# A change to a kernel

A Trainium2 kernel in raw Bass. Each change is traced through the code before it is run; then its result is given, and at the end why.

## The reference

~~~python
import numpy as np
import jax
import jax.numpy as jnp
def _softmax(x, axis=-1):
    return jax.nn.softmax(x, axis=axis)
def _gelu(x):
    return jax.nn.gelu(x, approximate=True)
def _silu(x):
    return jax.nn.silu(x)
def _sigmoid(x):
    return jax.nn.sigmoid(x)
def _layernorm(x, axis=-1, eps=1e-05):
    m = jnp.mean(x, axis=axis, keepdims=True)
    v = jnp.var(x, axis=axis, keepdims=True)
    return (x - m) / jnp.sqrt(v + eps)
def _scatter_add(tgt, idx, src, axis=0):
    return tgt.at[idx].add(src)
def _segment_sum(src, seg, n):
    return jax.ops.segment_sum(src, seg, n)
kernel_name = 'mk_seq_preln_d1_jaxref_r8_162375'
def setup_inputs(seed: int=0):
    np.random.seed(seed)
    _w = jnp.asarray
    def _L0_attn_setup():
        import math
        import jax, jax.numpy as jnp
        import numpy as np
        D_MODEL = 128
        N_HEADS = 16
        D_K = D_MODEL // N_HEADS
        D_C = 32
        B, S = (2, 256)
        key = jax.random.key(seed)
        ks = jax.random.split(key, 7)
        sd = lambda fan_in: 1.0 / math.sqrt(fan_in)
        return {'x': jax.random.normal(ks[0], (B, S, D_MODEL), dtype=jnp.float32), 'W_dq': jax.random.uniform(ks[1], (D_MODEL, D_C), minval=-sd(D_MODEL), maxval=sd(D_MODEL), dtype=jnp.float32), 'W_uq': jax.random.uniform(ks[2], (D_C, N_HEADS * D_K), minval=-sd(D_C), maxval=sd(D_C), dtype=jnp.float32), 'W_dkv': jax.random.uniform(ks[3], (D_MODEL, D_C), minval=-sd(D_MODEL), maxval=sd(D_MODEL), dtype=jnp.float32), 'W_uk': jax.random.uniform(ks[4], (D_C, N_HEADS * D_K), minval=-sd(D_C), maxval=sd(D_C), dtype=jnp.float32), 'W_uv': jax.random.uniform(ks[5], (D_C, N_HEADS * D_K), minval=-sd(D_C), maxval=sd(D_C), dtype=jnp.float32), 'W_o': jax.random.uniform(ks[6], (N_HEADS * D_K, D_MODEL), minval=-sd(N_HEADS * D_K), maxval=sd(N_HEADS * D_K), dtype=jnp.float32)}
    _L0_attn_in = _L0_attn_setup()
    def _L0_ffn_setup():
        import jax, jax.numpy as jnp
        import numpy as np
        B, S, D = (4, 256, 128)
        O = 128
        E = 8
        K = 2
        key = jax.random.key(seed)
        k1, k2, k3, k4, k5 = jax.random.split(key, 5)
        scale = 1.0 / np.sqrt(D)
        x = jax.random.normal(k1, (B, S, D), dtype=jnp.float32)
        We = jax.random.uniform(k2, (E, D, O), dtype=jnp.float32, minval=-scale, maxval=scale)
        be = jax.random.uniform(k3, (E, O), dtype=jnp.float32, minval=-scale, maxval=scale)
        Wg = jax.random.uniform(k4, (D, E), dtype=jnp.float32, minval=-scale, maxval=scale)
        bg = jax.random.uniform(k5, (E,), dtype=jnp.float32, minval=-scale, maxval=scale)
        return {'x': x, 'We': We, 'be': be, 'Wg': Wg, 'bg': bg}
    _L0_ffn_in = _L0_ffn_setup()
    _d = {'L0_attn_x': _L0_attn_in['x'], 'L0_attn_W_dq': _L0_attn_in['W_dq'], 'L0_attn_W_uq': _L0_attn_in['W_uq'], 'L0_attn_W_dkv': _L0_attn_in['W_dkv'], 'L0_attn_W_uk': _L0_attn_in['W_uk'], 'L0_attn_W_uv': _L0_attn_in['W_uv'], 'L0_attn_W_o': _L0_attn_in['W_o'], 'L0_ffn_We': _L0_ffn_in['We'], 'L0_ffn_be': _L0_ffn_in['be'], 'L0_ffn_Wg': _L0_ffn_in['Wg'], 'L0_ffn_bg': _L0_ffn_in['bg']}
    _x0 = _d['L0_attn_x']
    _d['L0_attn_x'] = jax.random.normal(jax.random.fold_in(jax.random.key(seed), 1), (4, 512, 128), dtype=_x0.dtype)
    del _x0
    return _d
def reference(L0_attn_x, L0_attn_W_dq, L0_attn_W_uq, L0_attn_W_dkv, L0_attn_W_uk, L0_attn_W_uv, L0_attn_W_o, L0_ffn_We, L0_ffn_be, L0_ffn_Wg, L0_ffn_bg):
    def _L0_attn_ref(x, W_dq, W_uq, W_dkv, W_uk, W_uv, W_o):
        import math
        import jax, jax.numpy as jnp
        import numpy as np
        D_MODEL = 128
        N_HEADS = 16
        D_K = D_MODEL // N_HEADS
        D_C = 32
        B, S = (2, 256)
        Bx, Sx, _ = x.shape
        c_q = x @ W_dq
        Q = (c_q @ W_uq).reshape(Bx, Sx, N_HEADS, D_K)
        c_kv = x @ W_dkv
        K = (c_kv @ W_uk).reshape(Bx, Sx, N_HEADS, D_K)
        V = (c_kv @ W_uv).reshape(Bx, Sx, N_HEADS, D_K)
        scores = jnp.einsum('bqhd,bkhd->bhqk', Q, K) / math.sqrt(D_K)
        causal = jnp.tril(jnp.ones((Sx, Sx), dtype=bool))
        scores = jnp.where(causal, scores, -jnp.inf)
        attn = jax.nn.softmax(scores, axis=-1)
        out = jnp.einsum('bhqk,bkhd->bqhd', attn, V).reshape(Bx, Sx, N_HEADS * D_K)
        return out @ W_o
    def _L0_ffn_ref(x, We, be, Wg, bg):
        import jax, jax.numpy as jnp
        import numpy as np
        B, S, D = (4, 256, 128)
        O = 128
        E = 8
        K = 2
        b, s, d = x.shape
        x_flat = x.reshape(-1, d)
        gates = jax.nn.softmax(x_flat @ Wg + bg, axis=-1)
        topk_gates, topk_idx = jax.lax.top_k(gates, K)
        topk_gates = topk_gates / jnp.sum(topk_gates, axis=1, keepdims=True)
        expert_out = jnp.einsum('nd,edo->neo', x_flat, We) + be
        selected = jnp.take_along_axis(expert_out, topk_idx[:, :, None], axis=1)
        out = jnp.sum(selected * topk_gates[:, :, None], axis=1)
        return out.reshape(b, s, -1)
    x = L0_attn_x
    x = x + _L0_attn_ref(_layernorm(x, axis=-1), L0_attn_W_dq, L0_attn_W_uq, L0_attn_W_dkv, L0_attn_W_uk, L0_attn_W_uv, L0_attn_W_o)
    x = x + _L0_ffn_ref(_layernorm(x, axis=-1), L0_ffn_We, L0_ffn_be, L0_ffn_Wg, L0_ffn_bg)
    return x
_drawn_inputs = setup_inputs
def setup_inputs(seed=0):
    import zlib
    import numpy as np
    out = dict(_drawn_inputs(seed))
    spreads = {}
    factors = {'L0_attn_W_dq': 3.379, 'L0_attn_W_uq': 2.894, 'L0_attn_W_uk': 2.817}
    for name, (base, spread) in spreads.items():
        noise = np.random.default_rng([zlib.crc32(name.encode()), seed]).standard_normal(out[name].shape)
        drawn = base * np.exp(spread * noise) if base else spread * noise
        out[name] = jnp.asarray(drawn.astype(out[name].dtype))
    for name, factor in factors.items():
        out[name] = (out[name] * factor).astype(out[name].dtype)
    return out
~~~

## The kernel

This version passes the check below. Parts that the changes do not touch are left out, as marked.

~~~python
from contextlib import ExitStack
import concourse.bass as bass
from concourse import mybir
F32 = mybir.dt.float32
BF16 = mybir.dt.bfloat16
U32 = mybir.dt.uint32
ALU = mybir.AluOpType
ACT = mybir.ActivationFunctionType
AX = mybir.AxisListType
P = 128
SUB = 64
EPS = 1e-5
BIG = 1e30
PARTS = ((0, 0), (0, 1), (1, 0), (0, 2), (2, 0), (1, 1))
AT_XT, AT_C, AT_Q, AT_K, AT_V = 0, 2, 4, 6, 8
AT_OT0, AT_OT1, AT_ONT, AT_Y, AT_X2T, AT_LOG, AT_GT, AT_BIAS = 1, 3, 5, 7, 12, 14, 18, 20
AT_MOE, AT_LN1 = 1, 20
def fill_plan(SUBS, bank):
    plan = []
    for c in range(SUBS, 0, -1):
        m = min(4, bank // (SUB * c))
        m = 4 if m == 3 else m
        m = 2 if m == 2 else m
        for j in range(0, 4, m):
            plan.append((c, j, m))
    return plan
def build(nc, x, W_dq, W_uq, W_dkv, W_uk, W_uv, W_o, We, be, Wg, bg, out):
    B, S, D = x.shape
    C = W_dq.shape[1]
    NE, _, DO = We.shape
    H = 16
    DK = D // H
    T = S // P
    I = S // SUB
    NP = H // 2
    NU = 2 * B
    SCALE = float(DK) ** -0.5
    FILLS = fill_plan(I, S)
    NF = len(FILLS)
    NMF = NF + 1
    NDMA = len(PARTS) * 2 + 1
    with ExitStack() as ctx:
        def sb(name, shape, dt):
            return ctx.enter_context(nc.sbuf_tensor(name, shape, dt))
        def pb(name):
            return ctx.enter_context(nc.psum_tensor(name, [P, 512], F32))
        def sem(name):
            return ctx.enter_context(nc.semaphore(name))
        QS = sb("QS", [P, 2, H, S], BF16)
        KS = sb("KS", [P, 2, H, S], BF16)
        VB = sb("VB", [P, 2, I, NP, 32], F32)
        PR = sb("PR", [P, 2, 4, S], F32)
        X = sb("X", [P, B, T, D], F32)
        TOK = sb("TOK", [P, B, T, D], F32)
        FT = sb("FT", [P, B, T, P], F32)
        CT = sb("CT", [2 * C, B, S], F32)
        OT = sb("OT", [P, B, 2, S], F32)
        PT1 = sb("PT1", [P, 2, 2, S], BF16)
        PT2 = sb("PT2", [P, 2, 2, S], BF16)
        PT3 = sb("PT3", [P, 2, 2, S], BF16)
        RES = sb("RES", [P, 2, 2, S], F32)
        MX = sb("MX", [P, 2, 4, I], F32)
        SH = sb("SH", [4 * I, 2, 2, P], BF16)
        Wd = sb("Wd", [P, 2 * C], F32)
        Wu = sb("Wu", [2 * C, 2, P], F32)
        WP = sb("WP", [2 * C, P], F32)
        Wo = sb("Wo", [P, D], F32)
        WE = sb("WE", [P, NE, DO], F32)
        BE = sb("BE", [NE, DO], F32)
        WG = sb("WG", [P, NE], F32)
        BG = sb("BG", [P, NE], F32)
        ident = sb("ident", [P, P], F32)
        QM = sb("QM", [SUB, S], BF16)
        KM = sb("KM", [SUB, S], BF16)
        ZR = sb("ZR", [P, S], BF16)
        ON = sb("ON", [P, S], BF16)
        mhalf = sb("mhalf", [P, T], F32)
        iota8 = sb("iota8", [P, NE], F32)
        ST6 = sb("ST6", [P, 2, B, T, 6], F32)
        MV = sb("MV", [P, 2, B, T, 2], F32)
        VE = sb("VE", [P, 2, B, T], F32)
        RS = sb("RS", [P, 2, B, T], F32)
        RL = sb("RL", [P, B, 2, 16, 2], F32)
        LG = sb("LG", [P, B, T, NE], F32)
        TOP = sb("TOP", [P, B, T, 8], F32)
        TIX = sb("TIX", [P, B, T, 8], U32)
        TIF = sb("TIF", [P, B, T, 2], F32)
        DF = sb("DF", [P, B, T], F32)
        E1 = sb("E1", [P, B, T], F32)
        DEN = sb("DEN", [P, B, T], F32)
        G12 = sb("G12", [P, B, 2, T], F32)
        OH = sb("OH", [P, B, 2, T, NE], F32)
        GW = sb("GW", [P, B, 2, T, NE], F32)
        G = sb("G", [P, B, T, NE], F32)
        GT = sb("GT", [NE, B, S], F32)
        PROD = sb("PROD", [P, 2, NE, DO], F32)
# ... lines 97 to 99 left out
        SM = [pb("SM0"), pb("SM1")]
        SA = [pb("SA0"), pb("SA1")]
        PV = pb("PV")
        MA = pb("MA")
        MB = pb("MB")
        ME = pb("ME")
# ... lines 106 to 108 left out
        s_const = sem("constants_made")
        s_on1 = sem("one_rows_made")
        s_vz = sem("value_zeros_made")
        s_vone = sem("value_ones_made")
        s_pad = sem("pad_rows_in")
        s_mask = sem("mask_rows_made")
        s_st = [sem("ln1_stats"), sem("ln2_stats")]
        s_mv = [sem("ln1_meanvar"), sem("ln2_meanvar")]
        s_ve = [sem("ln1_var_eps"), sem("ln2_var_eps")]
# ... lines 118 to 123 left out
        s_pp = [sem("q_in_psum"), sem("k_in_psum")]
        s_p1 = [sem("q_part1"), sem("k_part1")]
        s_r = [sem("q_rest"), sem("k_rest")]
# ... lines 127 to 161 left out
        s_me = [sem("experts_lo_weighted"), sem("experts_hi_weighted")]
# ... lines 163 to 166 left out
        def stacked(b):
            return 16 * NDMA * (b // 2 + 1)
        @block.sync
        def _(sp):
            for b in range(B):
                sp.dma_start(X[:, b, :, :], x[b].rearrange("(t p) d -> p t d", p=P)).then_inc(s_x[b], 16)
                if b == 0:
                    sp.dma_start(Wd[:, 0:C], W_dq).then_inc(s_w, 16)
                    sp.dma_start(Wd[:, C:2 * C], W_dkv).then_inc(s_w, 16)
                    sp.dma_start(Wu[0:C, 0, :], W_uq).then_inc(s_w, 16)
                    sp.dma_start(Wu[C:2 * C, 0, :], W_uk).then_inc(s_w, 16)
                    sp.dma_start(Wu[C:2 * C, 1, :], W_uv).then_inc(s_w, 16)
            sp.wait_ge(s_on1, 1)
            for par in range(2):
                sp.dma_start(QS[120:128, par, :, :], ZR[:, :]).then_inc(s_pad, 16)
                sp.dma_start(KS[112:120, par, :, :], ON[:, :]).then_inc(s_pad, 16)
                sp.dma_start(KS[120:128, par, :, :], ZR[:, :]).then_inc(s_pad, 16)
            def stack(b):
                if b >= 2:
                    sp.wait_ge(s_saf, NF * 2 * (b - 1))
                sp.dma_start(QS[112:120, b % 2, :, :], ZR[:, :]).then_inc(s_qs[b % 2], 16)
                for level in range(3):
                    for o in range(2):
                        sp.wait_ge((s_p1, s_p2, s_p3)[level][o], b + 1)
                        src = (PT1, PT2, PT3)[level][:, b % 2, o, :]
                        for n, pair in enumerate(PARTS):
                            if pair[o] == level:
                                r = 64 + 8 * n
                                sp.dma_start((QS, KS)[o][r:r + 8, b % 2, :, :], src).then_inc(s_qs[b % 2], 16)
            def shift_rows(u):
                sp.wait_ge(s_smr, NMF * (u + 1))
                g = u % 2
                for part in range(2):
                    for s in range(2):
                        h = NP * s + 4 * g
                        sp.dma_start(QS[112 + part:113 + part, (u // 2) % 2, h:h + 4, :], SH[:, u % 2, part, SUB * s:SUB * s + SUB]).then_inc(s_sh[u % 2], 16)
            def store(b):
                for t in range(T):
                    sp.wait_ge(s_o, T * b + t + 1)
                    sp.dma_start(out[b, t * P:(t + 1) * P, :], TOK[:, b, t, :]).then_inc(s_store, 16)
            stack(0)
            for u in range(-1, NU):
                b = u // 2
                if u % 2 == 0 and b + 1 < B:
                    stack(b + 1)
# ... lines 212 to 215 left out
            store(B - 1)
            sp.wait_ge(s_store, 16 * B * T)
        @block.gpsimd
        def _(pool):
            pool.memset(ZR[:, :], 0.0).then_inc(s_const, 1)
            pool.memset(ON[:, :], 0.0).then_inc(s_const, 1)
            pool.memset(ident[:, :], 0.0).then_inc(s_const, 1)
            pool.memset(mhalf[:, :], -0.5).then_inc(s_const, 1)
            pool.wait_ge(s_const, 4)
            pool.memset(ON[0:32, :], 1.0).then_inc(s_on1, 1)
            pool.wait_ge(s_on1, 1)
            pool.affine_select(out=ident[:, :], in_=ident[:, :], compare_op=ALU.not_equal, fill=1.0, base=0,
                               pattern=[[-1, P]], channel_multiplier=1).then_inc(s_const, 1)
            pool.wait_ge(s_const, 5)
            pool.affine_select(out=QM[:, :], in_=ZR[0:SUB, :], compare_op=ALU.not_equal, fill=1.0, base=0,
                               pattern=[[0, I], [-1, SUB]], channel_multiplier=1).then_inc(s_const, 1)
            pool.affine_select(out=KM[:, :], in_=ZR[0:SUB, :], compare_op=ALU.is_ge, fill=-BIG, base=0,
                               pattern=[[0, I], [-1, SUB]], channel_multiplier=1).then_inc(s_const, 1)
            pool.wait_ge(s_const, 7)
            pool.iota(iota8[:, :], pattern=[[1, NE]], base=0, channel_multiplier=0,
                      allow_small_or_imprecise_dtypes=True).then_inc(s_const, 1)
            def rstd(k, b):
                pool.wait_ge(s_ve[k], b + 1)
                pool.tensor_tensor(RS[:, k, b, :], VE[:, k, b, :], mhalf[:, :], ALU.pow).then_inc(s_rs[k], 1)
            def third_parts(b):
                for o in range(2):
                    pool.wait_ge(s_p2[o], b + 1)
                    if b >= 2:
                        pool.wait_ge(s_qs[b % 2], stacked(b - 2))
                    pool.tensor_tensor(PT3[:, b % 2, o, :], RES[:, b % 2, o, :], PT2[:, b % 2, o, :],
                                       ALU.subtract).then_inc(s_p3[o], 1)
            def expert_sums(b, t):
                n = T * b + t
                pr = PROD[:, n % 2, :, :]
                pool.wait_ge(s_me[0], n + 1)
                pool.wait_ge(s_me[1], n + 1)
                pool.tensor_tensor(SUM4[:, :, :], pr[:, 0:4, :], pr[:, 4:8, :], ALU.add).then_inc(s_sum, 1)
                pool.wait_ge(s_sum, 3 * n + 1)
# ... lines 254 to 285 left out
        def _(pe):
            def xT(b):
                pe.wait_ge(s_const, 5)
                pe.wait_ge(s_ln[0], T * (b + 1))
                if b >= 1:
                    pe.wait_ge(s_v, 2 * b)
                for t in range(T):
                    last = pe.transpose(MA[:, t * P:(t + 1) * P], TOK[:, b, t, :], ident[:, :])
                last.then_inc(s_xtp, 1)
            def down(b):
                pe.wait_ge(s_w, 16 * 10)
                pe.wait_ge(s_xt, b + 1)
                pe.matmul(MA[0:2 * C, :], Wd[:, :], FT[:, b, :, :].rearrange("p t n -> p (t n)"),
                          start=True, stop=True).then_inc(s_cp, 1)
            def up(b, o):
                pe.wait_ge(s_c, b + 1)
                if o == 1:
                    pe.wait_ge(s_r[0], b + 1)
                pe.wait_ge(s_wp, 1)
                pe.matmul(MA[:, :], WP[C * o:C * o + C, :], CT[C * o:C * o + C, b, :], start=True, stop=True).then_inc(s_pp[o], 1)
            def values(b):
                pe.wait_ge(s_r[1], b + 1)
                w = Wu[C:2 * C, 1, :].rearrange("k (p s e) -> k s p e", s=2, e=DK)
                for i in range(I):
                    for s in range(2):
                        last = pe.matmul(MA[SUB * s:SUB * s + SUB, SUB * i:SUB * i + SUB],
                                         CT[C:2 * C, b, SUB * i:SUB * i + SUB], w[:, s], start=True, stop=True)
                last.then_inc(s_vp, 1)
            def max_fill(u, n):
                b, g, F = u // 2, u % 2, NMF * u + n
                if n == 0 and g == 0:
                    pe.wait_ge(s_qs[b % 2], stacked(b))
                    pe.wait_ge(s_mask, 2 * (b % 2 + 1))
                    pe.wait_ge(s_pad, 96)
                if F >= 2:
                    pe.wait_ge(s_smr, F - 1)
                c, j0, m = FILLS[n]
                i, bank = c - 1, SM[F % 2]
                for j in range(m):
                    for rows in ((64, 128), (0, 128)):
                        k0, k1 = (0, SUB * i) if rows[0] else (SUB * i, SUB * c)
                        if k0 == k1:
                            continue
                        for s in range(2):
                            h = NP * s + 4 * g + j0 + j
                            last = pe.matmul(bank[SUB * s:SUB * s + SUB, SUB * c * j + k0:SUB * c * j + k1],
                                             QS[rows[0]:rows[1], b % 2, h, SUB * i:SUB * c],
                                             KS[rows[0]:rows[1], b % 2, h, k0:k1], start=True, stop=True)
                last.then_inc(s_smf, 1)
            def max_turn(u):
                F = NMF * u + NF
                pe.wait_ge(s_smr, F)
                pe.transpose(SM[F % 2][0:4 * I, 0:P], MX[:, u % 2, :, :].rearrange("p j i -> p (j i)"),
                             ident[:, :]).then_inc(s_smf, 1)
            def att_fill(u, n):
                b, g, F = u // 2, u % 2, NF * u + n
                if n == 0:
                    pe.wait_ge(s_sh[u % 2], 64 * (u // 2 + 1))
                if F >= 2:
                    pe.wait_ge(s_exp, F - 1)
                c, j0, m = FILLS[n]
                i, bank = I - c, SA[F % 2]
                for j in range(m):
                    for rows in ((0, 128), (64, 128)):
                        q0, q1 = (0, SUB) if not rows[0] else (SUB, SUB * c)
                        if q0 == q1:
                            continue
                        for s in range(2):
                            h = NP * s + 4 * g + j0 + j
                            last = pe.matmul(bank[SUB * s:SUB * s + SUB, SUB * c * j + q0:SUB * c * j + q1],
                                             KS[rows[0]:rows[1], b % 2, h, SUB * i:SUB * i + SUB],
                                             QS[rows[0]:rows[1], b % 2, h, SUB * i + q0:SUB * i + q1],
                                             start=True, stop=True)
                last.then_inc(s_saf, 1)
            def pv(u, i):
                b, g = u // 2, u % 2
                done = sum(1 for c, _, _ in FILLS if I - c <= i)
                pe.wait_ge(s_exp, NF * u + done)
                if i == 0:
                    pe.wait_ge(s_v, 2 * (b + 1))
                    pe.wait_ge(s_vone, 2)
                    if u >= 1:
                        pe.wait_ge(s_ot, u)
                for j in range(4):
                    last = pe.matmul(PV[32 * j:32 * j + 32, SUB * i:S], VB[:, b % 2, i, 4 * g + j, :],
                                     PR[:, i % 2, j, 0:S - SUB * i], start=(i == 0), stop=(i == I - 1))
                last.then_inc(s_pv, 1)
            def oT(b, half):
                pe.wait_ge(s_ot, 2 * b + 2)
                if half:
                    pe.wait_ge(s_on, 2 * b + 1)
                elif b >= 1:
                    pe.wait_ge(s_me[1], T * b)
                for tt in range(2):
                    t = 2 * half + tt
                    for g in range(2):
                        last = pe.transpose(MB[:, (2 * tt + g) * P:(2 * tt + g + 1) * P],
                                            OT[:, b, g, t * P:(t + 1) * P], ident[:, :])
                last.then_inc(s_otp, 1)
            def onT(b):
                pe.wait_ge(s_on, 2 * b + 2)
                for t in range(T):
                    last = pe.transpose(MB[:, t * P:(t + 1) * P], TOK[:, b, t, :], ident[:, :])
                last.then_inc(s_ontp, 1)
            def y(b):
                if b == 0:
                    pe.wait_ge(s_w, 16 * 10)
                pe.wait_ge(s_ont, b + 1)
                for t in range(T):
                    last = pe.matmul(MB[:, t * D:(t + 1) * D], FT[:, b, t, :], Wo[:, :], start=True, stop=True)
                last.then_inc(s_yp, 1)
            def x2T(b):
                pe.wait_ge(s_ln[1], T * (b + 1))
                for t in range(T):
                    last = pe.transpose(MB[:, t * P:(t + 1) * P], TOK[:, b, t, :], ident[:, :])
                last.then_inc(s_x2tp, 1)
            def logits(b):
                pe.wait_ge(s_x2t, b + 1)
                for t in range(T):
                    last = pe.matmul(MB[:, t * NE:(t + 1) * NE], FT[:, b, t, :], WG[:, :], start=True, stop=True)
                last.then_inc(s_lgp, 1)
            def gT(b):
                pe.wait_ge(s_g, b + 1)
                for t in range(T):
                    last = pe.transpose(MB[0:NE, t * P:(t + 1) * P], G[:, b, t, :], ident[:, :])
                last.then_inc(s_gtp, 1)
            def bias(b):
                pe.wait_ge(s_gt, b + 1)
                for t in range(T):
                    last = pe.matmul(MB[:, t * DO:(t + 1) * DO], GT[:, b, t * P:(t + 1) * P], BE[:, :],
                                     start=True, stop=True)
                last.then_inc(s_bp, 1)
            def experts(b, k):
                t, half = k // 2, k % 2
                n = T * b + t
                if half == 0 and n >= 1:
                    pe.wait_ge(s_me[0], n)
                if half == 1:
                    if t == 0:
                        pe.wait_ge(s_xb, b + 1)
                    else:
                        pe.wait_ge(s_me[1], n)
                pe.matmul((ME, MB)[half][:, :], FT[:, b, t, :],
                          WE[:, 4 * half:4 * half + 4, :].rearrange("p e n -> p (e n)"),
                          start=True, stop=True).then_inc(s_mep[half], 1)
            xT(0)
            down(0)
            up(0, 0)
            up(0, 1)
            values(0)
            for u in range(-1, NU):
                b = u // 2
                for n in range(NF):
                    if u >= 0:
                        att_fill(u, n)
                    if u + 1 < NU:
                        max_fill(u + 1, n)
                    if u >= 0 and n >= 1 and FILLS[n][0] != FILLS[n - 1][0]:
                        pv(u, I - FILLS[n - 1][0])
                    if u % 2 == 0 and b + 1 < B:
                        if n == AT_XT:
                            xT(b + 1)
# ... lines 448 to 452 left out
                            up(b + 1, 1)
                        if n == AT_V:
                            values(b + 1)
                    if u % 2 == 0 and b >= 1:
                        if n == AT_OT0:
                            oT(b - 1, 0)
                        if n == AT_OT1:
# ... lines 460 to 471 left out
                            bias(b - 1)
                    if u % 2 == 1 and b >= 1 and n % 2 == AT_MOE % 2 and n // 2 < 2 * T:
                        experts(b - 1, n // 2)
                if u >= 0:
                    pv(u, I - 1)
                if u + 1 < NU:
                    max_turn(u + 1)
            b = B - 1
            oT(b, 0)
            oT(b, 1)
            onT(b)
# ... lines 483 to 490 left out
        def _(act):
# ... lines 492 to 496 left out
            def copy_xT(b):
                act.wait_ge(s_xtp, b + 1)
                act.copy(FT[:, b, :, :].rearrange("p t n -> p (t n)"), MA[:, :]).then_inc(s_xt, 1)
            def copy_c(b):
                act.wait_ge(s_cp, b + 1)
                act.copy(CT[:, b, :], MA[0:2 * C, :]).then_inc(s_c, 1)
            def part1(b, o):
                act.wait_ge(s_pp[o], b + 1)
                if b >= 2:
                    act.wait_ge(s_qs[b % 2], stacked(b - 2))
                act.copy(PT1[:, b % 2, o, :], MA[:, :]).then_inc(s_p1[o], 1)
            def copy_v(b):
                act.wait_ge(s_vp, b + 1)
                act.wait_ge(s_vone, 2)
                if b >= 2:
                    act.wait_ge(s_pv, I * 2 * (b - 1))
                for s in range(2):
                    act.copy(VB[SUB * s:SUB * s + SUB, b % 2, :, :, DK * s:DK * s + DK],
                             MA[SUB * s:SUB * s + SUB, :].rearrange("k (i p e) -> k i p e", i=I, e=DK)
                             ).then_inc(s_v, 1)
            def shift_high(u):
                F = NMF * u + NF
                act.wait_ge(s_smf, F + 1)
                if u >= 2:
                    act.wait_ge(s_sh[u % 2], 64 * (u // 2))
                act.mul(SH[:, u % 2, 0, :], SM[F % 2][0:4 * I, 0:P], -1.0).then_inc(s_hi, 1)
            def exp(u, n):
                F = NF * u + n
                c, j0, m = FILLS[n]
                i = I - c
                act.wait_ge(s_saf, F + 1)
                if I * u + i >= 2:
                    act.wait_ge(s_pv, I * u + i - 1)
                act.activation(PR[:, i % 2, j0:j0 + m, 0:SUB * c],
                               SA[F % 2][:, 0:m * SUB * c].rearrange("p (j w) -> p j w", j=m),
                               ACT.Exp, scale=SCALE).then_inc(s_exp, 1)
            def copy_pv(u):
                act.wait_ge(s_pv, I * (u + 1))
                act.copy(OT[:, u // 2, u % 2, :], PV[:, :]).then_inc(s_ot, 1)
            def copy_onT(b):
                act.wait_ge(s_ontp, b + 1)
                act.copy(FT[:, b, :, :].rearrange("p t n -> p (t n)"), MB[:, :]).then_inc(s_ont, 1)
            def copy_x2T(b):
                act.wait_ge(s_x2tp, b + 1)
                act.copy(FT[:, b, :, :].rearrange("p t n -> p (t n)"), MB[:, :]).then_inc(s_x2t, 1)
            def top_exp(b):
                act.wait_ge(s_df, b + 1)
                act.activation(E1[:, b, :], DF[:, b, :], ACT.Exp).then_inc(s_e1, 1)
            def copy_gT(b):
                act.wait_ge(s_gtp, b + 1)
                act.copy(GT[:, b, :], MB[0:NE, :]).then_inc(s_gt, 1)
            def weigh_hi(b, t):
                n = T * b + t
                act.wait_ge(s_mep[1], n + 1)
                act.wait_ge(s_g, b + 1)
                if n >= 2:
                    act.wait_ge(s_o, n - 1)
                for e in range(4):
                    last = act.activation(PROD[:, n % 2, 4 + e, :], MB[:, e * DO:(e + 1) * DO], ACT.Copy,
                                          scale=G[:, b, t, 4 + e:5 + e])
                last.then_inc(s_me[1], 1)
            act.wait_ge(s_w, 16 * 10)
            act.copy(WP[:, :].rearrange("k (e s p) -> k p s e", s=2, p=NP),
# ... lines 560 to 562 left out
            part1(0, 0)
            part1(0, 1)
            copy_v(0)
            for u in range(-1, NU):
                b = u // 2
                for n in range(NF):
                    if u >= 0:
                        exp(u, n)
                    if u % 2 == 0 and b + 1 < B:
                        if n == AT_XT:
                            copy_xT(b + 1)
# ... lines 574 to 578 left out
                            part1(b + 1, 1)
                        if n == AT_V:
                            copy_v(b + 1)
                    if u % 2 == 0 and b >= 1:
                        if n == AT_ONT:
                            copy_onT(b - 1)
                        if n == AT_X2T:
                            copy_x2T(b - 1)
                        if n == AT_LOG + 2:
                            top_exp(b - 1)
                        if n == AT_GT:
                            copy_gT(b - 1)
                    if u % 2 == 1 and b >= 1 and n % 4 == 3 and n // 4 < T:
                        weigh_hi(b - 1, n // 4)
                if u >= 0:
                    copy_pv(u)
                if u + 1 < NU:
                    shift_high(u + 1)
            b = B - 1
            copy_onT(b)
            copy_x2T(b)
            top_exp(b)
# ... lines 601 to 604 left out
        def _(dve):
            def norm(k, b):
                for t in range(T):
                    dve.bn_stats(ST6[:, k, b, t, :], X[:, b, t, :]).then_inc(s_st[k], 1)
                dve.wait_ge(s_st[k], T * (b + 1))
                for t in range(T):
                    dve.bn_aggr(MV[:, k, b, t, :], ST6[:, k, b, t, :]).then_inc(s_mv[k], 1)
                dve.wait_ge(s_mv[k], T * (b + 1))
                dve.tensor_scalar(VE[:, k, b, :], MV[:, k, b, :, 1], EPS, None, ALU.add).then_inc(s_ve[k], 1)
            def norm_out(k, b):
                dve.wait_ge(s_rs[k], b + 1)
                for t in range(T):
                    dve.tensor_scalar(TOK[:, b, t, :], X[:, b, t, :], MV[:, k, b, t, 0:1],
                                      RS[:, k, b, t:t + 1], ALU.subtract, ALU.mult).then_inc(s_ln[k], 1)
            def mask_rows(par):
                dve.wait_ge(s_const, 7)
                for o in range(2):
                    dve.tensor_copy((QS, KS)[o][0:SUB, par, :, :],
                                    (QM, KM)[o][:, :].unsqueeze(1).to_broadcast([SUB, H, S])).then_inc(s_mask, 1)
            def rest(b, o):
                dve.wait_ge(s_p1[o], b + 1)
                if b >= 2:
                    dve.wait_ge(s_qs[b % 2], stacked(b - 2))
                dve.tensor_tensor(RES[:, b % 2, o, :], MA[:, :], PT1[:, b % 2, o, :],
                                  ALU.subtract).then_inc(s_r[o], 1)
                dve.wait_ge(s_r[o], b + 1)
                dve.tensor_copy(PT2[:, b % 2, o, :], RES[:, b % 2, o, :]).then_inc(s_p2[o], 1)
            def maxima(u, n):
                F = NMF * u + n
                c, j0, m = FILLS[n]
                dve.wait_ge(s_smf, F + 1)
                if n == 0 and u >= 2:
                    dve.wait_ge(s_smf, NMF * (u - 1))
                dve.tensor_reduce(MX[:, u % 2, j0:j0 + m, c - 1],
                                  SM[F % 2][:, 0:m * SUB * c].rearrange("p (j w) -> p j w", j=m),
                                  AX.X, ALU.max).then_inc(s_smr, 1)
            def shift_low(u):
                F = NMF * u + NF
                dve.wait_ge(s_hi, u + 1)
                dve.scalar_tensor_tensor(out=SH[:, u % 2, 1, :], in0=SM[F % 2][0:4 * I, 0:P], scalar=-1.0,
                                         in1=SH[:, u % 2, 0, :], op0=ALU.mult, op1=ALU.subtract
                                         ).then_inc(s_smr, 1)
            def normalise(b, half):
                k = 2 * b + half
                dve.wait_ge(s_otp, k + 1)
                o = MB[:, :].rearrange("p (a c) -> p a c", c=32)
                dve.reciprocal(RL[:, b, half, :, :], o[:, :, 2 * DK:2 * DK + 2]).then_inc(s_rl, 1)
                dve.wait_ge(s_rl, k + 1)
                dve.tensor_tensor(
                    TOK[:, b, 2 * half:2 * half + 2, :].rearrange("p t (a s e) -> p (t a) s e", s=2, e=DK),
                    o[:, :, 0:2 * DK].rearrange("p a (s e) -> p a s e", s=2),
                    RL[:, b, half, :, :].unsqueeze(3).to_broadcast([P, 16, 2, DK]), ALU.mult).then_inc(s_on, 1)
            def residual(b):
                dve.wait_ge(s_yp, b + 1)
                xb = X[:, b, :, :].rearrange("p t d -> p (t d)")
                dve.tensor_tensor(xb, MB[:, :], xb, ALU.add).then_inc(s_x1, 1)
                dve.wait_ge(s_x1, b + 1)
            def router(b):
# ... lines 663 to 665 left out
                dve.tensor_tensor(LG[:, b, :, :], MB[:, 0:T * NE].rearrange("p (t e) -> p t e", t=T),
                                  BG[:, :].unsqueeze(1).to_broadcast([P, T, NE]), ALU.add).then_inc(s_lg, 1)
                dve.wait_ge(s_lg, b + 1)
                for t in range(T):
# ... lines 670 to 673 left out
                    dve.max_index(TIX[:, b, t, :], TOP[:, b, t, :], LG[:, b, t, :]).then_inc(s_tix, 1)
                dve.wait_ge(s_tix, T * (b + 1))
                dve.tensor_copy(TIF[:, b, :, :], TIX[:, b, :, 0:2]).then_inc(s_gate, 1)
                dve.wait_ge(s_const, 8)
                dve.wait_ge(s_gate, 8 * b + 1)
                for k in range(2):
                    dve.tensor_tensor(OH[:, b, k, :, :], iota8[:, :].unsqueeze(1).to_broadcast([P, T, NE]),
# ... lines 681 to 696 left out
            def add_bias(b):
                dve.wait_ge(s_bp, b + 1)
                xb = X[:, b, :, :].rearrange("p t d -> p (t d)")
                dve.tensor_tensor(xb, MB[:, :], xb, ALU.add).then_inc(s_xb, 1)
            def weigh_lo(b, t):
                n = T * b + t
                dve.wait_ge(s_mep[0], n + 1)
                dve.wait_ge(s_g, b + 1)
                if n >= 2:
                    dve.wait_ge(s_o, n - 1)
                dve.tensor_tensor(PROD[:, n % 2, 0:4, :], ME[:, :].rearrange("p (e o) -> p e o", e=4),
                                  G[:, b, t, 0:4].unsqueeze(2).to_broadcast([P, 4, DO]),
                                  ALU.mult).then_inc(s_me[0], 1)
            dve.wait_ge(s_x[0], 16)
            norm(0, 0)
            norm_out(0, 0)
            mask_rows(0)
            rest(0, 0)
            rest(0, 1)
            mask_rows(1)
            for u in range(-1, NU):
                b = u // 2
                for n in range(NF):
                    if u + 1 < NU:
                        maxima(u + 1, n)
                    if u % 2 == 0 and b + 1 < B:
                        if n == AT_Q:
                            rest(b + 1, 0)
                        if n == AT_K:
                            rest(b + 1, 1)
                    if u % 2 == 0 and b >= 1:
                        if n == AT_OT0:
                            normalise(b - 1, 0)
                        if n == AT_OT1:
# ... lines 731 to 763 left out
_INS = ["L0_attn_x", "L0_attn_W_dq", "L0_attn_W_uq", "L0_attn_W_dkv", "L0_attn_W_uk", "L0_attn_W_uv",
        "L0_attn_W_o", "L0_ffn_We", "L0_ffn_be", "L0_ffn_Wg", "L0_ffn_bg"]
def kernel(**inputs):
# ... lines 767 to 772 left out
    for name in _INS:
        a = _np.ascontiguousarray(inputs[name])
        arrays[f"in_{name}_dram"] = a
        args.append(nc.dram_tensor(f"in_{name}_dram", a.shape, _mybir.dt.from_np(a.dtype), kind="ExternalInput").ap())
    shape = inputs["L0_attn_x"].shape
    args.append(nc.dram_tensor("out_0_dram", shape, _mybir.dt.float32, kind="ExternalOutput").ap())
# ... lines 779 to 782 left out
~~~

## The check

Each version is built for the chip and then run in the instruction-level simulator with its race detector on. The run must end, and the outputs must be finite and agree with the reference within bounds. A version can fail by a data race, a semaphore race, a deadlock, NaN or inf, wrong values, a read of memory that it has not written, or a refusal by the build. The simulator fills memory that was never written with NaN and refuses most reads of bytes that still belong to an earlier tile.

## Change 1, to the kernel above

~~~diff
--- before.py
+++ after.py
@@ -12,8 +12,9 @@
 EPS = 1e-5
 BIG = 1e30
 PARTS = ((0, 0), (0, 1), (1, 0), (0, 2), (2, 0), (1, 1))
-AT_XT, AT_C, AT_Q, AT_K, AT_V = 0, 2, 4, 6, 8
-AT_OT0, AT_OT1, AT_ONT, AT_Y, AT_X2T, AT_LOG, AT_GT, AT_BIAS = 1, 3, 5, 7, 12, 14, 18, 20
+AT_XT, AT_C, AT_Q, AT_K, AT_V = 0, 1, 3, 4, 6
+LAG = 6
+AT_OT0, AT_OT1, AT_ONT, AT_Y, AT_X2T, AT_LOG, AT_GT, AT_BIAS = 8, 9, 11, 12, 16, 17, 20, 21
 AT_MOE, AT_LN1 = 1, 20
 def fill_plan(SUBS, bank):
     plan = []
@@ -70,8 +71,8 @@
         WG = sb("WG", [P, NE], F32)
         BG = sb("BG", [P, NE], F32)
         ident = sb("ident", [P, P], F32)
-        QM = sb("QM", [SUB, S], BF16)
-        KM = sb("KM", [SUB, S], BF16)
+        identb = sb("identb", [P, P], BF16)
+        MSK = sb("MSK", [P, 2, SUB], BF16)
         ZR = sb("ZR", [P, S], BF16)
         ON = sb("ON", [P, S], BF16)
         mhalf = sb("mhalf", [P, T], F32)
@@ -111,7 +112,7 @@
         s_vz = sem("value_zeros_made")
         s_vone = sem("value_ones_made")
         s_pad = sem("pad_rows_in")
-        s_mask = sem("mask_rows_made")
+        s_zero = [sem("zero_rows_made0"), sem("zero_rows_made1")]
         s_st = [sem("ln1_stats"), sem("ln2_stats")]
         s_mv = [sem("ln1_meanvar"), sem("ln2_meanvar")]
         s_ve = [sem("ln1_var_eps"), sem("ln2_var_eps")]
@@ -181,6 +182,10 @@
                 sp.dma_start(QS[120:128, par, :, :], ZR[:, :]).then_inc(s_pad, 16)
                 sp.dma_start(KS[112:120, par, :, :], ON[:, :]).then_inc(s_pad, 16)
                 sp.dma_start(KS[120:128, par, :, :], ZR[:, :]).then_inc(s_pad, 16)
+            def zero_rows(par):
+                for o in range(2):
+                    sp.dma_start((QS, KS)[o][0:64, par, :, :],
+                                 ZR[0:64, :].unsqueeze(1).to_broadcast([64, H, S])).then_inc(s_zero[par], 16)
             def stack(b):
                 if b >= 2:
                     sp.wait_ge(s_saf, NF * 2 * (b - 1))
@@ -205,6 +210,7 @@
                     sp.wait_ge(s_o, T * b + t + 1)
                     sp.dma_start(out[b, t * P:(t + 1) * P, :], TOK[:, b, t, :]).then_inc(s_store, 16)
             stack(0)
+            zero_rows(1)
             for u in range(-1, NU):
                 b = u // 2
                 if u % 2 == 0 and b + 1 < B:
@@ -226,12 +232,17 @@
             pool.wait_ge(s_on1, 1)
             pool.affine_select(out=ident[:, :], in_=ident[:, :], compare_op=ALU.not_equal, fill=1.0, base=0,
                                pattern=[[-1, P]], channel_multiplier=1).then_inc(s_const, 1)
-            pool.wait_ge(s_const, 5)
-            pool.affine_select(out=QM[:, :], in_=ZR[0:SUB, :], compare_op=ALU.not_equal, fill=1.0, base=0,
-                               pattern=[[0, I], [-1, SUB]], channel_multiplier=1).then_inc(s_const, 1)
-            pool.affine_select(out=KM[:, :], in_=ZR[0:SUB, :], compare_op=ALU.is_ge, fill=-BIG, base=0,
-                               pattern=[[0, I], [-1, SUB]], channel_multiplier=1).then_inc(s_const, 1)
-            pool.wait_ge(s_const, 7)
+            pool.affine_select(out=identb[:, :], in_=ZR[:, 0:P], compare_op=ALU.not_equal, fill=1.0, base=0,
+                               pattern=[[-1, P]], channel_multiplier=1).then_inc(s_const, 1)
+            for o, sign in ((0, 1), (1, -1)):
+                pool.affine_select(out=MSK[:, o, :], in_=ZR[:, 0:SUB], compare_op=ALU.is_ge, fill=-BIG,
+                                   base=-SUB * sign, pattern=[[-sign, SUB]],
+                                   channel_multiplier=sign).then_inc(s_const, 1)
+            pool.wait_ge(s_const, 8)
+            for o, sign in ((0, 1), (1, -1)):
+                pool.affine_select(out=MSK[0:SUB, o, :], in_=ZR[0:SUB, 0:SUB], compare_op=ALU.is_ge, fill=-BIG,
+                                   base=0, pattern=[[-sign, SUB]], channel_multiplier=sign).then_inc(s_const, 1)
+            pool.wait_ge(s_const, 10)
             pool.iota(iota8[:, :], pattern=[[1, NE]], base=0, channel_multiplier=0,
                       allow_small_or_imprecise_dtypes=True).then_inc(s_const, 1)
             def rstd(k, b):
@@ -299,12 +310,12 @@
                           start=True, stop=True).then_inc(s_cp, 1)
             def up(b, o):
                 pe.wait_ge(s_c, b + 1)
-                if o == 1:
-                    pe.wait_ge(s_r[0], b + 1)
+                if o == 1 and b >= 3:
+                    pe.wait_ge(s_me[0], T * (b - 2))
                 pe.wait_ge(s_wp, 1)
-                pe.matmul(MA[:, :], WP[C * o:C * o + C, :], CT[C * o:C * o + C, b, :], start=True, stop=True).then_inc(s_pp[o], 1)
+                pe.matmul((MA, ME)[o][:, :], WP[C * o:C * o + C, :], CT[C * o:C * o + C, b, :], start=True, stop=True).then_inc(s_pp[o], 1)
             def values(b):
-                pe.wait_ge(s_r[1], b + 1)
+                pe.wait_ge(s_r[0], b + 1)
                 w = Wu[C:2 * C, 1, :].rearrange("k (p s e) -> k s p e", s=2, e=DK)
                 for i in range(I):
                     for s in range(2):
@@ -315,22 +326,22 @@
                 b, g, F = u // 2, u % 2, NMF * u + n
                 if n == 0 and g == 0:
                     pe.wait_ge(s_qs[b % 2], stacked(b))
-                    pe.wait_ge(s_mask, 2 * (b % 2 + 1))
+                    pe.wait_ge(s_zero[b % 2], 32 if b % 2 else 2)
+                    pe.wait_ge(s_const, 10)
                     pe.wait_ge(s_pad, 96)
                 if F >= 2:
                     pe.wait_ge(s_smr, F - 1)
                 c, j0, m = FILLS[n]
                 i, bank = c - 1, SM[F % 2]
                 for j in range(m):
-                    for rows in ((64, 128), (0, 128)):
-                        k0, k1 = (0, SUB * i) if rows[0] else (SUB * i, SUB * c)
-                        if k0 == k1:
-                            continue
-                        for s in range(2):
-                            h = NP * s + 4 * g + j0 + j
-                            last = pe.matmul(bank[SUB * s:SUB * s + SUB, SUB * c * j + k0:SUB * c * j + k1],
-                                             QS[rows[0]:rows[1], b % 2, h, SUB * i:SUB * c],
-                                             KS[rows[0]:rows[1], b % 2, h, k0:k1], start=True, stop=True)
+                    for s in range(2):
+                        h = NP * s + 4 * g + j0 + j
+                        pe.matmul(bank[SUB * s:SUB * s + SUB, SUB * c * j:SUB * c * (j + 1)],
+                                  QS[:, b % 2, h, SUB * i:SUB * c], KS[:, b % 2, h, 0:SUB * c],
+                                  start=True, stop=False, skip_group_check=True)
+                last = pe.matmul(bank[:, 0:m * SUB * c].rearrange("p (j w) -> p j w", j=m)[:, :, SUB * i:SUB * c],
+                                 identb[:, :], MSK[:, 0, :].unsqueeze(1).to_broadcast([P, m, SUB]),
+                                 start=False, stop=True, skip_group_check=True)
                 last.then_inc(s_smf, 1)
             def max_turn(u):
                 F = NMF * u + NF
@@ -346,16 +357,14 @@
                 c, j0, m = FILLS[n]
                 i, bank = I - c, SA[F % 2]
                 for j in range(m):
-                    for rows in ((0, 128), (64, 128)):
-                        q0, q1 = (0, SUB) if not rows[0] else (SUB, SUB * c)
-                        if q0 == q1:
-                            continue
-                        for s in range(2):
-                            h = NP * s + 4 * g + j0 + j
-                            last = pe.matmul(bank[SUB * s:SUB * s + SUB, SUB * c * j + q0:SUB * c * j + q1],
-                                             KS[rows[0]:rows[1], b % 2, h, SUB * i:SUB * i + SUB],
-                                             QS[rows[0]:rows[1], b % 2, h, SUB * i + q0:SUB * i + q1],
-                                             start=True, stop=True)
+                    for s in range(2):
+                        h = NP * s + 4 * g + j0 + j
+                        pe.matmul(bank[SUB * s:SUB * s + SUB, SUB * c * j:SUB * c * (j + 1)],
+                                  KS[:, b % 2, h, SUB * i:SUB * i + SUB], QS[:, b % 2, h, SUB * i:S],
+                                  start=True, stop=False, skip_group_check=True)
+                last = pe.matmul(bank[:, 0:m * SUB * c].rearrange("p (j w) -> p j w", j=m)[:, :, 0:SUB],
+                                 identb[:, :], MSK[:, 1, :].unsqueeze(1).to_broadcast([P, m, SUB]),
+                                 start=False, stop=True, skip_group_check=True)
                 last.then_inc(s_saf, 1)
             def pv(u, i):
                 b, g = u // 2, u % 2
@@ -418,8 +427,10 @@
             def experts(b, k):
                 t, half = k // 2, k % 2
                 n = T * b + t
-                if half == 0 and n >= 1:
-                    pe.wait_ge(s_me[0], n)
+                if half == 0:
+                    pe.wait_ge(s_r[1], min(b + 3, B))
+                    if n >= 1:
+                        pe.wait_ge(s_me[0], n)
                 if half == 1:
                     if t == 0:
                         pe.wait_ge(s_xb, b + 1)
@@ -433,15 +444,16 @@
             up(0, 0)
             up(0, 1)
             values(0)
-            for u in range(-1, NU):
+            for u in range(-1, NU + 1):
                 b = u // 2
-                for n in range(NF):
-                    if u >= 0:
-                        att_fill(u, n)
+                for n in range(NF if u < NU else LAG):
+                    a = NF * u + n - LAG
+                    if a >= 0:
+                        att_fill(a // NF, a % NF)
                     if u + 1 < NU:
                         max_fill(u + 1, n)
-                    if u >= 0 and n >= 1 and FILLS[n][0] != FILLS[n - 1][0]:
-                        pv(u, I - FILLS[n - 1][0])
+                    if a >= 1 and FILLS[a % NF][0] != FILLS[(a - 1) % NF][0]:
+                        pv((a - 1) // NF, I - FILLS[(a - 1) % NF][0])
                     if u % 2 == 0 and b + 1 < B:
                         if n == AT_XT:
                             xT(b + 1)
@@ -453,7 +465,7 @@
                             up(b + 1, 1)
                         if n == AT_V:
                             values(b + 1)
-                    if u % 2 == 0 and b >= 1:
+                    if u % 2 == 0 and 1 <= b < B:
                         if n == AT_OT0:
                             oT(b - 1, 0)
                         if n == AT_OT1:
@@ -472,10 +484,9 @@
                             bias(b - 1)
                     if u % 2 == 1 and b >= 1 and n % 2 == AT_MOE % 2 and n // 2 < 2 * T:
                         experts(b - 1, n // 2)
-                if u >= 0:
-                    pv(u, I - 1)
                 if u + 1 < NU:
                     max_turn(u + 1)
+            pv(NU - 1, I - 1)
             b = B - 1
             oT(b, 0)
             oT(b, 1)
@@ -504,7 +515,7 @@
                 act.wait_ge(s_pp[o], b + 1)
                 if b >= 2:
                     act.wait_ge(s_qs[b % 2], stacked(b - 2))
-                act.copy(PT1[:, b % 2, o, :], MA[:, :]).then_inc(s_p1[o], 1)
+                act.copy(PT1[:, b % 2, o, :], (MA, ME)[o][:, :]).then_inc(s_p1[o], 1)
             def copy_v(b):
                 act.wait_ge(s_vp, b + 1)
                 act.wait_ge(s_vone, 2)
@@ -563,11 +574,14 @@
             part1(0, 0)
             part1(0, 1)
             copy_v(0)
-            for u in range(-1, NU):
+            for u in range(-1, NU + 1):
                 b = u // 2
-                for n in range(NF):
-                    if u >= 0:
-                        exp(u, n)
+                for n in range(NF if u < NU else LAG):
+                    a = NF * u + n - LAG
+                    if a >= 0:
+                        exp(a // NF, a % NF)
+                    if a >= NF and a % NF == 1:
+                        copy_pv(a // NF - 1)
                     if u % 2 == 0 and b + 1 < B:
                         if n == AT_XT:
                             copy_xT(b + 1)
@@ -579,21 +593,20 @@
                             part1(b + 1, 1)
                         if n == AT_V:
                             copy_v(b + 1)
-                    if u % 2 == 0 and b >= 1:
+                    if u % 2 == 0 and 1 <= b < B:
                         if n == AT_ONT:
                             copy_onT(b - 1)
                         if n == AT_X2T:
                             copy_x2T(b - 1)
-                        if n == AT_LOG + 2:
+                        if n == AT_LOG + 1:
                             top_exp(b - 1)
                         if n == AT_GT:
                             copy_gT(b - 1)
                     if u % 2 == 1 and b >= 1 and n % 4 == 3 and n // 4 < T:
                         weigh_hi(b - 1, n // 4)
-                if u >= 0:
-                    copy_pv(u)
                 if u + 1 < NU:
                     shift_high(u + 1)
+            copy_pv(NU - 1)
             b = B - 1
             copy_onT(b)
             copy_x2T(b)
@@ -616,16 +629,15 @@
                 for t in range(T):
                     dve.tensor_scalar(TOK[:, b, t, :], X[:, b, t, :], MV[:, k, b, t, 0:1],
                                       RS[:, k, b, t:t + 1], ALU.subtract, ALU.mult).then_inc(s_ln[k], 1)
-            def mask_rows(par):
-                dve.wait_ge(s_const, 7)
+            def zero_rows():
                 for o in range(2):
-                    dve.tensor_copy((QS, KS)[o][0:SUB, par, :, :],
-                                    (QM, KM)[o][:, :].unsqueeze(1).to_broadcast([SUB, H, S])).then_inc(s_mask, 1)
+                    dve.memset((QS, KS)[o][0:64, 0, :, :].rearrange("p h n -> p (h n)").bitcast(U32),
+                               0).then_inc(s_zero[0], 1)
             def rest(b, o):
                 dve.wait_ge(s_p1[o], b + 1)
                 if b >= 2:
                     dve.wait_ge(s_qs[b % 2], stacked(b - 2))
-                dve.tensor_tensor(RES[:, b % 2, o, :], MA[:, :], PT1[:, b % 2, o, :],
+                dve.tensor_tensor(RES[:, b % 2, o, :], (MA, ME)[o][:, :], PT1[:, b % 2, o, :],
                                   ALU.subtract).then_inc(s_r[o], 1)
                 dve.wait_ge(s_r[o], b + 1)
                 dve.tensor_copy(PT2[:, b % 2, o, :], RES[:, b % 2, o, :]).then_inc(s_p2[o], 1)
@@ -674,7 +686,7 @@
                     dve.max_index(TIX[:, b, t, :], TOP[:, b, t, :], LG[:, b, t, :]).then_inc(s_tix, 1)
                 dve.wait_ge(s_tix, T * (b + 1))
                 dve.tensor_copy(TIF[:, b, :, :], TIX[:, b, :, 0:2]).then_inc(s_gate, 1)
-                dve.wait_ge(s_const, 8)
+                dve.wait_ge(s_const, 11)
                 dve.wait_ge(s_gate, 8 * b + 1)
                 for k in range(2):
                     dve.tensor_tensor(OH[:, b, k, :, :], iota8[:, :].unsqueeze(1).to_broadcast([P, T, NE]),
@@ -710,21 +722,20 @@
             dve.wait_ge(s_x[0], 16)
             norm(0, 0)
             norm_out(0, 0)
-            mask_rows(0)
+            zero_rows()
             rest(0, 0)
             rest(0, 1)
-            mask_rows(1)
             for u in range(-1, NU):
                 b = u // 2
                 for n in range(NF):
                     if u + 1 < NU:
                         maxima(u + 1, n)
                     if u % 2 == 0 and b + 1 < B:
-                        if n == AT_Q:
+                        if n == AT_Q + 1:
                             rest(b + 1, 0)
-                        if n == AT_K:
+                        if n == AT_K + 1:
                             rest(b + 1, 1)
-                    if u % 2 == 0 and b >= 1:
+                    if u % 2 == 0 and 1 <= b < B:
                         if n == AT_OT0:
                             normalise(b - 1, 0)
                         if n == AT_OT1:
~~~

### Trace

1. Hunks in order.
- Constants: new AT_ slots, `LAG = 6`.
- QM and KM go; `identb` [128,128] and `MSK` [128,2,64] in bf16 come in. `s_mask` becomes `s_zero[0..1]`.
- Sync: `zero_rows(1)` DMAs ZR into rows 0:64 of parity 1 of QS and KS.
- Pool: builds `identb` and `MSK`; `s_const` counts change.
- PE `up`/`values`: the K projection goes to ME; waits change.
- PE `max_fill`/`att_fill`: one 128-row matmul per (j, s) with `start=True, stop=False`, then one mask matmul with `start=False`.
- PE `experts`: new wait on `s_r[1]`.
- PE and ACT loops: `att_fill`, `pv`, `exp`, `copy_pv` lag by LAG.
- DVE: memset of parity 0 rows, `rest` reads ME, `s_const` 11, shifted slots.

2. Sizes. S=512, I=8, B=4, T=4, NU=8. In `fill_plan`, m = min(4, 512 // (64c)): c=8..5 gives m=1 (16 fills), c=4 and c=3 give m=2 (4 fills), c=2 and c=1 give m=4 (2 fills). NF=22, which fits AT_BIAS=21. Fills 16 to 21 have m>1.

3. `s_const`. Four memsets give 4. Then ident 5, identb 6, two MSK 8, `wait_ge(s_const, 8)`, two more 10, wait 10, iota 11. PE's wait at 10 and DVE's at 11 agree with these counts. The removed `pool.wait_ge(s_const, 5)` leaves four increments in flight while `xT` waits `s_const >= 5`. Could 5 be met by identb instead of ident? All four increments come from Pool's own queue. The Trainium skill, GPSIMD Engine Reference, says each core takes its share of one instruction after finishing its share of the one before, so ident is ahead of identb on every core. This stays a possible complaint only.

4. MSK values. The first pair writes all 128 partitions with base -64·sign. The second pair rewrites 0:64 after the wait at 8. For o=0, row p of each half and column k keep 0 where p-k >= 0 and get -BIG otherwise, which masks key > query. For o=1 the sign flips, matching the key-major bank of `att_fill`. ZR was set before the wait at 4. Values and ordering hold.

5. Zero rows. Parity 0 has two DVE memsets, and PE waits `s_zero[0] >= 2`. Parity 1 has two DMAs, and PE waits 32, the full count. The sync queue waited `s_on1`, which follows Pool's wait at 4, so ZR is written first. The DMA moves 64×16 runs of 1 KiB, well under the descriptor limit. Rows 64:128 are filled as before, so the 128-row operands read written bytes.

6. Written-bits in fills with m=1. For c=8: the s=0 matmul writes partitions 0:64, columns 0:512, with `start=True`; s=1 writes 64:128. The quadrants differ, so neither clears the other. The mask matmul with `start=False` finds bits set and adds. The result is score plus mask.

7. Written-bits in fills with m>1. Take `max_fill` n=16 (c=4, m=2, i=3).
- j=0 writes columns 0:256 with `start=True` on both halves.
- j=1 writes 256:512 with `start=True` on the same quadrants of the same bank.
- The Trainium skill, PSUM — Partial Sum Buffer, states that a first matmul clears the bits over the whole 2 KiB bank on the quadrants it writes. A later matmul without that flag overwrites where the bit is clear, and no error is raised.
- After j=1, columns 0:256 have clear bits. The mask matmul covers 192:256 and 448:512. It adds on 448:512 and overwrites 192:256 with the bare mask, 0 or -BIG.
- The diagonal block loses its scores for every j < m-1. `skip_group_check=True` is set on all these matmuls, and its name points to a group check being switched off.

8. Following it through the maxima. For heads with j < m-1, MX at c=4,3,2 becomes max(true off-diagonal scores, 0). At c=1 (i=0) it is 0 for j=0..2. These values are finite, and `shift_rows` puts their negation into QS rows 112 and 113.

9. Following it through `att_fill`. n=16: c=4, i=4, and the mask covers the first 64 columns of each j block.
- For j < m-1 the diagonal block becomes 0 or -BIG, so both score and shift are gone and `exp` gives 1 or 0.
- This hits key blocks i=4,5 (half the heads) and i=6,7 (three quarters). Their diagonal weights are 1, beside off-diagonal weights exp(SCALE·(s - max)) that are at most 1. That distorts the softmax heavily.

Does it overflow or divide by zero? The wrong maxima belong to query blocks 0..3. Their diagonal is in att fills with i=0..3, c=8..5, m=1, which keep real scores with an under-estimated shift. Overflow needs SCALE·(s - shift) > 88. From the weight ranges: c_q std ≈ 0.577·3.38 = 1.95, Q std ≈ 1.95·0.577·2.89 = 3.3, K std ≈ 0.577·0.577·2.82 = 0.94. The scaled score std is about 3.1, so maxima near 15 to 20 stay far from 88. The shift is never more than that range above a row's scores, so the denominators stay positive. The output is finite and wrong.

10. Deadlock under the lag?
- PE `pv(u, 0)` is issued at a = 22u+4 (n=10) and waits `s_ot >= u`. ACT issues `copy_pv(u-1)` at a = 22u+1 (n=7), waiting `s_pv >= 8u`. PE issues `pv(u-1, 7)` at a = 22u (n=6), which is earlier.
- `oT(b-1, 0)` at n=8 needs `s_ot >= 2b`, given at n=7.
- `copy_v(b+1)` at n=6 waits `s_pv >= 16b`, reached by `pv(2b-1, 7)` at n=6, ahead of `values` on PE.
- Last trip: u=8, n=0..5 gives a=170..175, and `pv(7, 7)` and `copy_pv(7)` follow the loop.
- `stack(b+1)` waits `s_saf >= 44b`, reached at n=5 of u=2b. `shift_rows` for unit 2b+1 is not needed until u=2b+1, n=6. Lines 212 to 215 are left out.
- The printed lines form no cycle.

11. ME and MA.
- `up(b,1)` for b=3 waits `s_me[0] >= 4`, the last read by `weigh_lo(0, 3)`. For b<3 no expert has run yet.
- ME reuse between `up(b,1)` and `rest(b-1,1)` is ordered through `max_fill`'s wait on `s_qs`, whose stack DMAs waited `s_p2`.
- `experts(b)` waits `s_r[1] >= min(b+3, 4)`, which covers `rest(b+2, 1)`, itself behind `s_p1`.
- `values(b)` waits `s_r[0]`, after `part1(b,0)` and `rest(b,0)` have read MA.
- `xT` waits `s_v >= 2b`.
- These accesses are ordered.

12. QS and KS parity reuse. The zero DMA into rows 112:120 sits behind `s_saf`. `shift_rows(u)` writes head group g rows behind `s_smr >= NMF*(u+1)`, which follows `max_fill(u)`'s reads of them, and the readers of that parity from batch b-2 were fenced by `stack`. SH reuse keeps its `s_sh` wait. PR reuse keeps `s_pv >= I*u+i-1`.

13. The deciding lines of expert_sums, gates, kernel, router and the DVE tail slots are left out. The operands `top_exp` at n=18 and `copy_gT` at n=20 depend on cannot be traced there.

14. Weighing. The overwrite in step 7 happens on every schedule, since the simulator follows the written-bits, and step 9 shows the result stays finite. The `s_const >= 5` wait in step 3 and the unseen slots are only possible faults. A refusal of the strided output or the broadcast operand is not supported by any printed line. The forecast is that the run ends with finite values that differ from the reference.

Verdict before the run: it gives wrong values (chance of passing: 6 in 100).

### Result

The version gave wrong values.

~~~text
output 0 (4, 512, 128): relative error 9.317e-02 (under 2e-2 is asked for); farthest at (1, 304, 36): -0.5880554914474487 for -2.1184537410736084
~~~

## Trying a fix

Steps 7 and 9 found this fault. The message's relative error 9.317e-02, against 2e-2, is their finite corruption. Its farthest row, 304, lies in query block 4, whose diagonal `att_fill` takes with c=4, m=2. Each bank half must be started once per fill, in `max_fill` too.

~~~diff
--- before.py
+++ after.py
@@ -339,5 +339,5 @@
                         pe.matmul(bank[SUB * s:SUB * s + SUB, SUB * c * j:SUB * c * (j + 1)],
                                   QS[:, b % 2, h, SUB * i:SUB * c], KS[:, b % 2, h, 0:SUB * c],
-                                  start=True, stop=False, skip_group_check=True)
+                                  start=(j == 0), stop=False, skip_group_check=True)
                 last = pe.matmul(bank[:, 0:m * SUB * c].rearrange("p (j w) -> p j w", j=m)[:, :, SUB * i:SUB * c],
                                  identb[:, :], MSK[:, 0, :].unsqueeze(1).to_broadcast([P, m, SUB]),
@@ -362,5 +362,5 @@
                         pe.matmul(bank[SUB * s:SUB * s + SUB, SUB * c * j:SUB * c * (j + 1)],
                                   KS[:, b % 2, h, SUB * i:SUB * i + SUB], QS[:, b % 2, h, SUB * i:S],
-                                  start=True, stop=False, skip_group_check=True)
+                                  start=(j == 0), stop=False, skip_group_check=True)
                 last = pe.matmul(bank[:, 0:m * SUB * c].rearrange("p (j w) -> p j w", j=m)[:, :, 0:SUB],
                                  identb[:, :], MSK[:, 1, :].unsqueeze(1).to_broadcast([P, m, SUB]),
~~~

At j=0 each s clears its own two quadrants of the bank. Later j find clear bits in their disjoint columns, overwrite old data and set the bits, so the mask matmul adds in every block. Fills with m=1 are unchanged. No semaphore count or memory size moves. The remaining risk is a second value error in left-out lines, hidden by the first; the printed masks, waits and buffer reuse give no sign of one. Chance of passing: 92 in 100.

The patched version passed the check.

The run confirms that one start per bank half in each fill lets the closing mask add in every block; the patched version was not run on a chip. The patch cures the fault, keeps the batched mask matmul and gives up no overlap. No run tested either hunk alone. "must be started once per fill" is too strong: masking each block before the next block's start would also do.

## Why change 1 failed

The rule comes from the Trainium skill, PSUM — Partial Sum Buffer: the flagged matmul clears the bits of the whole bank on its quadrants, and a later unflagged one overwrites where they are clear. Before the change, every matmul in `max_fill` and `att_fill` had `start=True, stop=True`, and nothing accumulated onto their banks afterwards. The same page says a chip gives wrong numbers here with no error.

The trace in hindsight. Step 7 decided it, and step 9 showed that the output stays finite. Step 9 holds in "off-diagonal weights exp(SCALE·(s - max)) that are at most 1". Its damaged key blocks 4 to 7 are read by query blocks 4 to 7 alone, whose maxima come from `max_fill` with c=5 to 8 and m=1, where nothing is lost.

Step 9's "under-estimated shift" is not true of every row: where a row's scores are all below 0, as they can be in query block 0, the mask's 0 lies above the true maximum. The output stays finite all the same.

The patched version keeps the `s_const >= 5` wait of step 3 and the strided mask output, and it passes, which settles both doubts for this check only. Steps 10 and 13 rested in part on left-out lines.

To carry over. When a change adds a closing `start=False` matmul over several column blocks of one PSUM bank, check that no `start=True` on the same bank and quadrants falls between a block's write and that closing matmul. Trace the loop trips where several blocks share a bank.
